# A change to a kernel

A Trainium2 kernel in raw Bass. Each change is traced through the code before it is run; then its result is given, and at the end why.

## The inputs

From the reference program:

~~~python
kernel_name = 'mk_gnn_preln_d1_gnn_r16_673c24'
~~~

The reference program's inputs, by name, type and shape:

~~~text
x: float32 [1024, 512]
src: int32 [16384]
dst: int32 [16384]
L0_gnn_cond: float32 [16, 256, 512]
L0_gnn_bn_w: float32 [512]
L0_gnn_bn_b: float32 [512]
L0_gnn_gcn_in_w: float32 [512, 512]
L0_gnn_gcn_in_b: float32 [512]
L0_gnn_gcn_out_w: float32 [512, 512]
L0_gnn_gcn_out_b: float32 [512]
L0_gnn_Wq: float32 [4, 512, 512]
L0_gnn_Wk: float32 [4, 512, 512]
L0_gnn_Wv: float32 [4, 512, 512]
L0_gnn_Wo: float32 [4, 512, 512]
L0_gnn_ln2_w: float32 [4, 512]
L0_gnn_ln2_b: float32 [4, 512]
L0_gnn_ln3_w: float32 [4, 512]
L0_gnn_ln3_b: float32 [4, 512]
L0_gnn_geglu_w: float32 [4, 512, 4096]
L0_gnn_geglu_b: float32 [4, 4096]
L0_gnn_ffo_w: float32 [4, 2048, 512]
L0_gnn_ffo_b: float32 [4, 512]
~~~

## The kernel

This version passes the check below. Parts that the changes do not touch are left out, as marked.

~~~python
import concourse.bass as bass
from concourse import mybir
from contextlib import ExitStack
def gnn_preln_kernel(
    nc: bass.Bass,
    x: bass.AP,
    src: bass.AP,
    dst: bass.AP,
    condT: bass.AP,
    pieces: bass.AP,
    cols: bass.AP,
    rows: bass.AP,
    out: bass.AP,
):
# ... lines 15 to 22 left out
    P = 128
    N, D = x.shape
    NT, KC = N // P, D // P
    GROUPS = condT.shape[0]
    M = condT.shape[3] // 2
    PAIRS = 4
    E = src.shape[0] * src.shape[1]
    CHUNKS = E // P
    HALF = N // 2
    L = (pieces.shape[0] - 10) // 32
    UNITS = GROUPS * PAIRS
# ... lines 34 to 39 stand in the diff
    FLUSHES = 3
    FLUSH = (CHUNKS + NT - 1) // FLUSHES
# ... lines 42 to 44 left out
    G_FIRST, G_STEP = 15, 14
# ... lines 46 to 54 left out
    with ExitStack() as ctx:
        def sb(name, shape, dt, where=ctx):
            return where.enter_context(nc.sbuf_tensor(name, shape, dt))
# ... lines 58 to 65 stand in the diff
        cols_sb = sb("cols_sb", [P, cols.shape[1]], f32)
        ident = sb("ident", [P, P], f32)
        mhalf = sb("mhalf", [P, NT], f32)
# ... lines 69 to 93 left out
        def overlay(*uses):
            made = []
            for use in uses:
                with ExitStack() as where:
                    made.append([sb(*one, where) for one in use])
            big = max(sum(size(one) for one in use) for use in uses)
            ctx.enter_context(nc.sbuf_tensor(f"room_of_{uses[0][0][0]}", [P, big], mybir.dt.int8))
            return made
        def size(one):
            n = 2 if one[2] in (f16, i16) else 4
# ... lines 104 to 109 stand in the diff
             ("iota1", [P, HALF], f16), ("shift", [P, HALF], f16), ("minus", [P, P], f16),
             ("before", [P, P], f16), ("ones16", [P, P], f16), ("ind", [P, NT, P], f16),
             ("ge", [P, SLOTS], f16), ("per_col", [P, NT], f16), ("need_row", [P, P], f16)],
            [("over_h", [P, 2, 1024], f32), ("raw0", [P, 2, 1024], f32)])
        (w_hi,), (_, pick1, lo_c1, xs_c1), (_, dig_h, xs_a) = overlay(
            [("w_hi", [P, 4, KC, D], f32r)],
            [("over_w", [P, KC, D], f32), ("pick1", [P, NT, PICKS], f32r), ("lo_c1", [P, N], f32r),
             ("xs_c1", [P, D], f32r)],
            [("over_wq_hi", [P, KC, D], f32), ("dig_h", [P, NT, HALF], f32), ("xs_a", [P, NT // 2, D], f32)])
        (w_lo,), (_, dig_l, xs_b) = overlay(
            [("w_lo", [P, 4, KC, D], f32r)],
            [("over_wq_lo", [P, KC, D], f32), ("dig_l", [P, NT, HALF], f32), ("xs_b", [P, NT // 2, D], f32)])
# ... lines 122 to 125 left out
        cond_hi, cond_lo, xT3_hi, xT3_lo = cond[0::2], cond[1::2], xT3[0::2], xT3[1::2]
        (at_lo,), (counts,), (z1, x1), (v_hi, v_lo), (wg_hi, wg_lo) = overlay(
            [("at_lo", [P, NT, N], f32r)],
            [("counts", [P, NT, N], f32)],
            [("z1", [P, NT, D], f32), ("x1", [P, NT, D], f32)],
            [("v_hi", [P, 2, 4, D], f32r), ("v_lo", [P, 2, 4, D], f32r)],
            [("wg_hi", [P, 2, KC, 2, 256], f32r), ("wg_lo", [P, 2, KC, 2, 256], f32r)])
        (x0T,), (oh_s2, oh_d2), (at16,), (xs_2,), (kT_hi, kT_lo, pT), (wf_hi, wf_lo) = overlay(
            [("x0T", [P, KC, N], f32)],
            [("oh_s2", [P, RING, P], f16), ("oh_d2", [P, RING, HALF], f16)],
            [("at16", [P, NT, N], i16)],
            [("xs_2", [P, NT, D], f32)],
            [("kT_hi", [P, 2 * M], f32r), ("kT_lo", [P, 2 * M], f32r),
# ... lines 139 to 147 left out
        (xs_lo,), (z3,), (f1_hi, f1_lo) = overlay(
            [("xs_lo", [P, NT, D], f32r)],
            [("z3", [P, NT, D], f32)],
            [("f1_hi", [P, 2, N], f32r), ("f1_lo", [P, 2, N], f32r)])
# ... lines 152 to 162 left out
        f_hi, f_lo = [f0_hi, f1_hi], [f0_lo, f1_lo]
# ... lines 164 to 197 left out
        ps = ctx.enter_context(nc.psum_tensor("ps", [P, 8, 512], f32))
# ... lines 199 to 205 left out
        stage_in = [sem("stage_in0"), sem("stage_in1")]
# ... lines 207 to 234 left out
        w_hi_ok, w_ok = sem("w_hi_ok"), sem("w_ok")
# ... lines 236 to 245 left out
        o_hi_ok, o_ok, wo_mm, h_att, z3_ok, h_bias = (sem("o_hi_ok"), sem("o_ok"), sem("wo_mm"),
                                                      sem("h_att"), sem("z3_ok"), sem("h_bias"))
        t3_mm, full3_ok, x3_hi_ok, x3_ok = sem("t3_mm"), sem("full3_ok"), sem("x3_hi_ok"), sem("x3_ok")
# ... lines 249 to 254 stand in the diff
            eng.sem_inc(waited, 1)
        def bits(ap):
            return ap.bitcast(f32)
        T3_BANK = [6, 6, 1, 1, 0, 0, 4, 5]
        def step_bank(j, a, s, v):
            return (6, 1)[v] if isinstance(j, int) and (j, a, s) == (0, 0, 0) else 2 * (s % 2) + v
        def attn_place(part, which, half):
# ... lines 262 to 273 stand in the diff
            sp.dma_start(ends_i[:, 1, :], dst).then_inc(ends_in, 16)
            for half in range(2):
                r = slice(half * NT // 2, (half + 1) * NT // 2)
                sp.dma_start(x1[:, r, :], x.rearrange("(t p) d -> p t d", p=P)[:, r, :]).then_inc(x_in[half], 16)
            sp.dma_start(cols_sb[:, :], cols).then_inc(cols_in, 16)
            sp.dma_start(bias_row[:, :], rows[0:1, :].partition_broadcast(P)).then_inc(row_in, 16)
            def piece(n, slot, first=False):
                if not first:
                    sp.wait_ge(w_ok, n - 1)
# ... lines 283 to 301 left out
            sp.wait_ge(c_lo, 2)
            load_raw(1)
            sp.wait_ge(gcn_ok, NT)
            sp.dma_start(bias_row[:, :], rows[1:2, :].partition_broadcast(P)).then_inc(row_in, 16)
            with sp.Fori(0, L) as l:
                with sp.Fori(2, GROUPS) as g:
# ... lines 308 to 324 stand in the diff
            sp.wait_ge(w_ok, FIRST_PIECES + PIECES * L)
            for half, buf in enumerate((xs_a, xs_b)):
                r = slice(half * NT // 2, (half + 1) * NT // 2)
                sp.dma_start(buf[:, :, :], x.rearrange("(t p) d -> p t d", p=P)[:, r, :])\
                  .then_inc(res_in[half], 16)
            for t in range(NT):
                sp.wait_ge(res_ok, t + 1)
                sp.dma_start(out[t * P:(t + 1) * P, :], h[:, t, :]).then_inc(out_done, 16)
            sp.wait_ge(out_done, 16 * NT)
# ... lines 334 to 336 left out
        def _(pool):
# ... lines 338 to 363 left out
            def w_low(n, slot, hi, lo):
                pool.wait_ge(w_hi_ok, n + 1)
                pool.tensor_tensor(lo, stage[:, slot, :], bits(hi), ALU.subtract).then_inc(w_ok, 1)
# ... lines 367 to 371 left out
            for half in range(2):
                part = slice(half * NT // 2, (half + 1) * NT // 2)
# ... lines 374 to 400 left out
            with pool.Fori(0, L) as l:
                norm0 = 2 * NT * l
                def x2_low(g):
                    pool.wait_ge(x2_hi_ok, GROUPS * l + g + 1)
                    pool.tensor_tensor(xT2_lo[:, :, :].rearrange("p k n -> p (k n)"), full[:, 0, :],
                                       bits(xT2_hi[:, :, :].rearrange("p k n -> p (k n)")),
                                       ALU.subtract).then_inc(x2_ok, 1)
# ... lines 408 to 413 left out
                def x3_low(t):
                    r = slice(t % 4 * P, (t % 4 + 1) * P)
# ... lines 416 to 459 stand in the diff
            def w_high(n, slot, place):
                wait_apart(act, stage_in[slot], 8 * n + (16 if slot == 0 else 8))
                act.activation(place, stage[:, slot, :], ACT.Copy).then_inc(w_hi_ok, 1)
            def cond_high(n, slot, part, raw):
                act.activation(cond_hi[slot][:, 2 * part:2 * part + 2, :].rearrange("p k n -> p (k n)"), raw[:, part, :],
                               ACT.Copy).then_inc(c_hi, 1)
            act.wait_ge(col_mm, 1)
            act.activation(per_col[:, :], ps[:, 0, 0:NT], ACT.Copy).then_inc(col_ok, 1)
            act.activation(deg[:, :], ps[:, 0, 0:NT], ACT.Copy).then_inc(col_ok, 1)
# ... lines 469 to 488 left out
            def z1_of(t):
                act.wait_ge(x_rs, 4)
                act.activation(z1[:, t, :], x1[:, t, :], ACT.Identity, scale=x_rstd[:, t:t + 1],
                               bias=x_nm[:, t:t + 1]).then_inc(x0_ok, 1)
# ... lines 493 to 497 left out
            def y_high(k):
                act.wait_ge(bn_ok, 3)
                act.activation(yT_hi[:, k, :], x0T[:, k, :], ACT.Identity, scale=bn[:, k:k + 1],
                               bias=bn[:, KC + k:KC + k + 1]).then_inc(y_hi, 1)
            def y_by_scalar(k):
                act.activation(y_place(k), x0T[:, k, :], ACT.Identity, scale=bn[:, k:k + 1],
                               bias=bn[:, KC + k:KC + k + 1]).then_inc(y_far, 1)
# ... lines 505 to 512 left out
            def sign(c):
                if c >= RING:
                    act.wait_ge(oh_used, c - RING + 1)
                act.activation(oh_d[:, c % RING, 0:SLOTS + 1], iota0[:, :], ACT.Sign, scale=-1.0,
                               bias=chunk[:, c:c + 1])\
# ... lines 518 to 538 left out
            for t in range(NT):
                first = G_FIRST + 1 + G_STEP * t
# ... lines 541 to 596 left out
            with act.Fori(0, L) as l:
# ... lines 598 to 612 left out
                def q_high(g):
                    act.wait_ge(qt_mm, g + 1)
                    for e in range(2):
                        r = slice(64 * e, 64 * e + 64)
                        last = act.activation(
                            qbd_hi[r, :, :, r],
                            ps[r, X_BANK, :].rearrange("d (p b n) -> d p b n", p=PAIRS, b=2), ACT.Copy)
                    last.then_inc(qb_hi_ok, 1)
                def o_high(g):
# ... lines 622 to 638 stand in the diff
                def unit(u, g, p, par, last=False, first=False, opens_last=False):
                    if first:
# ... lines 641 to 643 left out
                    for b in range(2):
                        e = act.activation(pe_[:, b, :], ps[:, S_BANK, b * M:(b + 1) * M], ACT.Exp,
                                           bias=nmx[:, b:b + 1], accum_out=rsum[:, b:b + 1])
# ... lines 647 to 702 left out
                with act.Fori(0, GROUPS // 2 - 1) as i:
                    body(2 * i, 0)
                    body(2 * i + 1, 1)
# ... lines 706 to 745 stand in the diff
                act.wait_ge(hT_mm, t + 1)
                act.activation(yT_hi[:, :, t * P:(t + 1) * P],
                               ps[:, t, :].rearrange("p (k n) -> p k n", n=P), ACT.Copy).then_inc(y_hi, 1)
# ... lines 749 to 762 left out
        def _(dve):
# ... lines 764 to 795 left out
            def x_stats_of(half):
                tiles = range(half * NT // 2, (half + 1) * NT // 2)
# ... lines 798 to 858 left out
            def cond_low(n, slot, part, raw):
                wait_apart(dve, c_hi, 2 * n + part + 1)
                place = slice(2 * part, 2 * part + 2)
                dve.tensor_tensor(cond_lo[slot][:, place, :].rearrange("p k n -> p (k n)"), raw[:, part, :],
                                  bits(cond_hi[slot][:, place, :].rearrange("p k n -> p (k n)")), ALU.subtract)\
                    .then_inc(c_lo, 1)
# ... lines 865 to 867 left out
            def first_w_low(n):
                dve.wait_ge(w_hi_ok, n + 1)
                which = max(FIRST_ORDER[n] - 2, 0) // 2
# ... lines 871 to 1087 left out
            with dve.Fori(0, L) as l:
# ... lines 1089 to 1190 left out
                def up_low(r):
                    n = FIRST_PIECES + PIECES * l + r
                    wait_apart(dve, w_hi_ok, n + 1)
                    dve.tensor_tensor(up_place(1, 0, r), stage[:, r, :], bits(up_place(0, 0, r)), ALU.subtract)\
                        .then_inc(w_ok, 1)
                def x2_low(g):
                    dve.wait_ge(x2_hi_ok, g + 1)
                    dve.tensor_tensor(xT2_lo[:, :, :].rearrange("p k n -> p (k n)"), full[:, 0, :],
                                      bits(xT2_hi[:, :, :].rearrange("p k n -> p (k n)")),
                                      ALU.subtract).then_inc(x2_ok, 1)
                def x3_low(t):
# ... lines 1202 to 1208 stand in the diff
                    for p in range(1, 4):
                        unit(u + p, gg, p, par, last, t=g)
                    if ahead:
# ... lines 1212 to 1234 left out
                    body(2 * i + 1, 1)
                    body(2 * i + 2, 0)
# ... lines 1237 to 1282 stand in the diff
                dve.wait_ge(y_hi, KC + t + 1)
                y_end = slice(t * P, (t + 1) * P)
                dve.tensor_tensor(yT_lo[:, :, y_end], ps[:, t, :].rearrange("p (k n) -> p k n", n=P),
                                  bits(yT_hi[:, :, y_end]), ALU.subtract).then_inc(y_lo, 1)
            gcn_end()
        @block.tensor
        def _(pe):
            def product(bank, steps, first=True, last=True):
                n = len(steps)
                for i, (l_hi, l_lo, r_hi, r_lo) in enumerate(steps):
                    pe.matmul(bank, l_hi, r_hi, start=(first and i == 0), stop=False)
                    pe.matmul(bank, l_hi, r_lo, start=False, stop=False)
                    end = pe.matmul(bank, l_lo, r_hi, start=False, stop=(last and i == n - 1))
                return end
# ... lines 1297 to 1314 left out
            for half in range(2):
                part = slice(4 * half, 4 * half + 4)
# ... lines 1317 to 1469 left out
            with pe.Fori(0, L) as l:
# ... lines 1471 to 1535 left out
                def t3(t):
# ... lines 1537 to 1542 left out
                    last.then_inc(t3_mm, 1)
                def mlp_product(j, a, s, v, r=slice(0, HALF)):
                    half, c = s // 2, s % 2
                    return product(ps[:, step_bank(j, a, s, v), r],
                                   [(wg_hi[:, a, k, v, c * P:(c + 1) * P], wg_lo[:, a, k, v, c * P:(c + 1) * P],
                                     xT3_hi[half][:, k, r], xT3_lo[half][:, k, r]) for k in range(KC)])
                def mlp_step(j, a, s):
# ... lines 1550 to 1555 stand in the diff
                    if opens_last:
                        t3(0)
# ... lines 1558 to 1561 left out
                    if p == 3 and last:
                        pe.wait_ge(w_ok, FIRST_PIECES + PIECES * l + 2)
# ... lines 1564 to 1618 left out
                    body(2 * i + 1, i, 1)
                    body(2 * i + 2, i + 1, 0)
# ... lines 1621 to 1640 stand in the diff
                mlp_product(0, 0, 1, 0, slice(0, 2 * P))
                wo_product(GROUPS * l + GROUPS - 1)
                mlp_product(0, 0, 1, 0, slice(2 * P, HALF))
                mlp_product(0, 0, 1, 1).then_inc(u_mm, 1)
                t3(7)
                pe.wait_ge(x3_ok, 2 + NT * l + 6)
                mlp_product(0, 0, 2, 0, slice(0, 2 * P))
                pe.wait_ge(ff_ok, 32 * l + 1)
                mlp_product(0, 0, 2, 1, slice(0, 2 * P))
                pe.wait_ge(x3_ok, 2 + NT * l + NT)
# ... lines 1651 to 1664 stand in the diff
                    last = pe.transpose(ps[:, t, k * P:(k + 1) * P], h[:, t, k * P:(k + 1) * P], ident[:, :])
                last.then_inc(hT_mm, 1)
            pe.wait_ge(w_ok, FIRST_PIECES + PIECES * L)
# ... lines 1668 to 1671 left out
def _arrays(inputs):
# ... lines 1673 to 1675 left out
    P, L = 128, a["Wq"].shape[0]
    def square(w):
        return list(w.reshape(2, 2, P, D).transpose(0, 2, 1, 3).reshape(2, P, 1024))
    attention = [[square(a[n][l]) for n in ("Wq", "Wk", "Wv", "Wo")] for l in range(L)]
    attention.append([square(a["gcn_out_w"])] * 4)
    pieces = square(a["gcn_in_w"]) + [p for m in attention[0] for p in m]
# ... lines 1682 to 1690 stand in the diff
    rows = np.concatenate([a["gcn_in_b"][None], a["ffo_b"], a["gcn_out_b"][None]])
    return {"x": a["x"], "src": a["src"].reshape(P, -1), "dst": a["dst"].reshape(P, -1), "condT": cond,
# ... lines 1693 to 1708 left out
~~~

## The check

Each version is built for the chip and then run in the instruction-level simulator with its race detector on. The run must end, and the outputs must be finite and agree with the reference within bounds. A version can fail by a data race, a semaphore race, a deadlock, NaN or inf, wrong values, a read of memory that it has not written, or a refusal by the build. The simulator fills memory that was never written with NaN and refuses most reads of bytes that still belong to an earlier tile. The race detector takes semaphore waits and drains, with what follows from them, as order. Queue order serves between TensorE's matmuls and transposes, except in the row-tile case below; on another engine it does not order a compute instruction's write after an earlier compute instruction's read, whatever the distance. It also counts as data races, when nothing orders them, two engines on one PSUM bank and 32-partition quadrant, reads included; two matmuls from different row tiles of one tiling mode into one bank and quadrant; and two Pool instructions in which different Q7 cores both read or both write the same 16 partitions, the cores being counted from each operand's start partition. A wait on an engine's compute instruction covers its earlier compute instructions. Most reads of SBUF or PSUM bytes last written under another tensor's name are refused, padding included.

## Change 1, to the kernel above

~~~diff
--- before.py
+++ after.py
@@ -34,6 +34,10 @@
     MG = 8
     PIECES = 4 * MG
     FIRST_PIECES = 10
+    SETS = 2 * (MG - 1)
+    A11, A12, A22, S1, S2, S3, S4 = range(7)
+    DOWN_PIECE = [2, 6, 10, 14, 18, 22, 25, 28]
+    AHEAD_PIECE = [5, 9, 13, 17, 21, 29, 30, 31]
     FIRST_ORDER = (0, 1, 2, 3, 8, 9, 4, 5, 6, 7)
     COL = {"bn_w": 0, "bn_b": 4, "ln2_w": 8, "ln2_b": 24, "ln3_w": 40, "ln3_b": 56, "geglu_b": 72}
     EPS = 1e-5
@@ -58,8 +62,6 @@
         def sem(name):
             return ctx.enter_context(nc.semaphore(name))
         stage = sb("stage", [P, 2, 1024], f32)
-        oT_hi = sb("oT_hi", [P, PAIRS, P], f32r)
-        oT_lo = sb("oT_lo", [P, PAIRS, P], f32r)
         o_full = sb("o_full", [P, PAIRS, P], f32)
         full = sb("full", [P, 2, D], f32)
         bias_row = sb("bias_row", [P, D], f32)
@@ -104,6 +106,9 @@
             for d in one[1][1:]:
                 n *= d
             return n
+        (oT_hi, oT_lo), (sums_s,) = overlay(
+            [("oT_hi", [P, PAIRS, P], f32r), ("oT_lo", [P, PAIRS, P], f32r)],
+            [("sums_s", [P, 4, 256], f32)])
         (h,), (oh_s, oh_d, iota0, iota1, shift, minus, before, ones16, ind, ge, per_col, need_row), (_, raw0) = overlay(
             [("h", [P, NT, D], f32)],
             [("oh_s", [P, RING, P], f16), ("oh_d", [P, RING, HALF], f16), ("iota0", [P, SLOTS + 1], f16),
@@ -249,6 +254,9 @@
         u_mm, gel_ok, ff_ok, f_hi_ok, f_ok, ffo_mm, h_ffo = (
             sem("u_mm"), sem("gel_ok"), sem("ff_ok"), sem("f_hi_ok"), sem("f_ok"), sem("ffo_mm"),
             sem("h_ffo"))
+        block_mm, p1_ok, sum_ok, s_ok, a_hi_ok = (sem("block_mm"), sem("p1_ok"), sem("sum_ok"), sem("s_ok"),
+                                                  sem("a_hi_ok"))
+        t_ok, t_hi_ok, t_lo_ok = sem("t_ok"), sem("t_hi_ok"), sem("t_lo_ok")
         block = ctx.enter_context(nc.Block())
         def wait_apart(eng, on, value):
             eng.wait_ge(on, value)
@@ -262,12 +270,34 @@
             return (w_hi, w_lo)[part][:, which, 2 * half:2 * half + 2, :].rearrange("p k n -> p (k n)")
         def up_place(part, a, r):
             return (wg_hi, wg_lo)[part][:, a, 2 * r:2 * r + 2].rearrange("p k v n -> p (k v n)")
-        def mlp_place(part, j, a, s):
-            if s == 0:
-                return (wf_hi, wf_lo)[part][:, a].rearrange("p c n -> p (c n)")
-            if s == 3 or (isinstance(j, int) and 2 * j + a == MG - 1):
-                return attn_place(part, j, a)
-            return up_place(part, 1 - a, s - 1)
+        def down_place(part, q):
+            return (wf_hi, wf_lo)[part][:, q % 2].rearrange("p c n -> p (c n)")
+        def set_piece(q, c):
+            return DOWN_PIECE[q - 1] + 1 + c
+        def set_place(part, c):
+            return (wg_hi, wg_lo)[part][:, 1 - c].rearrange("p k v n -> p (k v n)")[:, 0:7 * 256]\
+                .rearrange("p (b n) -> p b n", n=256)
+        def set_banks(q, c):
+            return range(0, 4) if (q + c) % 2 == 0 else range(4, 8)
+        def down_bank(q, t):
+            return 4 + t % 4 if q % 2 == 0 or q == MG - 1 else t % 4
+        def t_place(part, n):
+            w = (w_hi, w_lo)[part]
+            return {1: w[:, 3, 0:2, :], 2: w[:, 3, 2:4, :], 3: w[:, 2, 2:4, :],
+                    4: (xT3_hi, xT3_lo)[part][1][:, 0:2, :]}[n]
+        def x_block(n, tiles):
+            row, col = {11: (0, 0), 12: (0, 1), 21: (1, 0), 22: (1, 1)}[n]
+            return z3[:, 4 * col + tiles.start:4 * col + tiles.stop, 256 * row:256 * row + 256]
+        def t_sum(n, tiles):
+            return x_block({1: 11, 3: 12, 2: 22, 4: 21}[n], tiles)
+        def t_split(part, n, tiles):
+            return t_place(part, n)[:, :, tiles.start * P:tiles.stop * P].rearrange("p k (t n) -> p t k n", n=P)
+        def t_whole(n, tiles):
+            return t_sum(n, tiles).rearrange("p t (k n) -> p t k n", n=P)
+        T_TILES = (slice(0, 3), slice(3, 4))
+        pre = full[:, 0, :]
+        pre_5 = full[:, 1, :]
+        value = o_full[:, :, :].rearrange("p a n -> p (a n)")
         @block.sync
         def _(sp):
             sp.dma_start(ends_i[:, 0, :], src).then_inc(ends_in, 16)
@@ -308,17 +338,20 @@
                     sp.wait_ge(c_lo, 2 * GROUPS * l + 2 * g)
                     load_raw(g)
                 wait_apart(sp, c_lo, 2 * GROUPS * l + 2 * GROUPS)
-                with sp.Fori(0, MG // 2) as j:
-                    for a in range(2):
-                        for r in range(4):
-                            n = FIRST_PIECES + PIECES * l + 8 * j + 4 * a + r
-                            sp.wait_ge(w_ok, n - 1)
-                            sp.dma_start(stage[:, r % 2, :], pieces[n]).then_inc(stage_in[r % 2], 16)
+                for r in range(DOWN_PIECE[MG - 1] + 1):
+                    n = FIRST_PIECES + PIECES * l + r
+                    sp.wait_ge(w_ok, n - 1)
+                    sp.dma_start(stage[:, r % 2, :], pieces[n]).then_inc(stage_in[r % 2], 16)
                 sp.wait_ge(h_bias, GROUPS * l + GROUPS)
                 sp.dma_start(bias_row[:, :], rows[bass.ds(2 + l, 1), :].partition_broadcast(P)).then_inc(row_in, 16)
-                sp.wait_ge(w_ok, FIRST_PIECES + PIECES * l + PIECES)
+                sp.wait_ge(w_ok, FIRST_PIECES + PIECES * l + DOWN_PIECE[MG - 1] + 1)
                 load_raw(0)
                 wait_apart(sp, c_lo, 2 * GROUPS * l + 2 * GROUPS + 2)
+                for r in AHEAD_PIECE[5:]:
+                    n = FIRST_PIECES + PIECES * l + r
+                    sp.wait_ge(w_ok, n - 1)
+                    sp.dma_start(stage[:, r % 2, :], pieces[n]).then_inc(stage_in[r % 2], 16)
+                sp.wait_ge(w_ok, FIRST_PIECES + PIECES * l + PIECES)
                 load_raw(1)
             sp.wait_ge(ffo_mm, 64 * L - NT)
             sp.dma_start(at16b[:, :, :].rearrange("p t n -> p (t n)"), at_s).then_inc(at_in, 16)
@@ -416,44 +449,59 @@
                     pool.wait_ge(x3_hi_ok, NT * l + t + 1)
                     for ks in (slice(0, 2), slice(2, KC)):
                         last = pool.tensor_tensor(xT3_lo[t // 4][:, ks, r],
-                                                  full[:, t % 2, :].rearrange("p (k n) -> p k n", n=P)[:, ks, :],
+                                                  z3[:, t, :].rearrange("p (k n) -> p k n", n=P)[:, ks, :],
                                                   bits(xT3_hi[t // 4][:, ks, r]), ALU.subtract)
                     last.then_inc(x3_ok, 1)
-                def f_low(j, a, s):
-                    half, c = s // 2, s % 2
-                    pool.wait_ge(f_hi_ok, 32 * l + 8 * j + 4 * a + s + 1)
-                    pool.tensor_tensor(f_lo[a][:, c, half * HALF:(half + 1) * HALF], ff[:, s % 2, :],
-                                       bits(f_hi[a][:, c, half * HALF:(half + 1) * HALF]),
+                def f_low(q, s, half, c):
+                    pool.wait_ge(f_hi_ok, 32 * l + 4 * q + s + 1)
+                    pool.tensor_tensor(f_lo[q % 2][:, c, half * HALF:(half + 1) * HALF], ff[:, s % 2, :],
+                                       bits(f_hi[q % 2][:, c, half * HALF:(half + 1) * HALF]),
                                        ALU.subtract).then_inc(f_ok, 1)
-                def weights_low(j, a, s):
-                    w_low(FIRST_PIECES + PIECES * l + 8 * j + 4 * a + 2 + s, s % 2,
-                          mlp_place(0, j, a, s), mlp_place(1, j, a, s))
-                def mlp_step(j, a, s, weights=True):
-                    if weights:
-                        weights_low(j, a, s)
-                    f_low(j, a, s)
-                def mlp_group(j, a, last=False):
-                    for s in range(4):
-                        mlp_step(j, a, s, not (last and s >= 2))
+                def down_low(q):
+                    r = DOWN_PIECE[q]
+                    w_low(FIRST_PIECES + PIECES * l + r, r % 2, down_place(0, q), down_place(1, q))
+                def ahead_low(m):
+                    r = AHEAD_PIECE[m]
+                    w_low(FIRST_PIECES + PIECES * l + r, r % 2, attn_place(0, m // 2, m % 2), attn_place(1, m // 2, m % 2))
+                def set_low(q, c):
+                    r = set_piece(q, c)
+                    hi, lo = set_place(0, c), set_place(1, c)
+                    pool.wait_ge(a_hi_ok, SETS * l + 2 * (q - 1) + c + 1)
+                    pool.tensor_tensor(lo[:, 0:3, :], stage[:, r % 2, 256:1024].rearrange("p (b n) -> p b n", n=256),
+                                       bits(hi[:, 0:3, :]), ALU.subtract)
+                    pool.wait_ge(w_hi_ok, FIRST_PIECES + PIECES * l + r + 1)
+                    pool.tensor_tensor(lo[:, 3:7, :], sums_s[:, :, :], bits(hi[:, 3:7, :]), ALU.subtract).then_inc(w_ok, 1)
                 x3_low(0)
                 x3_low(1)
                 rsqrt(norm0 + 2 * NT - 2)
                 rsqrt(norm0 + 2 * NT - 1)
                 pool.wait_ge(z3_ok, NT * l + NT)
-                weights_low(0, 0, 0)
-                f_low(0, 0, 0)
-                mlp_step(0, 0, 1)
-                mlp_step(0, 0, 2)
-                mlp_step(0, 0, 3)
-                mlp_group(0, 1)
-                with pool.Fori(1, MG // 2 - 1) as j:
-                    mlp_group(j, 0)
-                    mlp_group(j, 1)
-                mlp_group(MG // 2 - 1, 0)
-                mlp_group(MG // 2 - 1, 1, last=True)
+                down_low(0)
+                f_low(0, 0, 0, 0)
+                f_low(0, 1, 0, 1)
+                set_low(1, 0)
+                f_low(0, 2, 1, 0)
+                f_low(0, 3, 1, 1)
+                set_low(1, 1)
+                ahead_low(0)
+                for q in range(1, MG):
+                    down_low(q)
+                    f_low(q, 0, 1, 0)
+                    f_low(q, 1, 0, 0)
+                    if q + 1 < MG:
+                        set_low(q + 1, 0)
+                    f_low(q, 2, 1, 1)
+                    f_low(q, 3, 0, 1)
+                    if q + 1 < MG:
+                        set_low(q + 1, 1)
+                    if q < 5:
+                        ahead_low(q)
+                ahead_low(5)
                 wait_apart(pool, f_ok, 2 + 32 * l + 32)
                 zero_q()
+                ahead_low(6)
                 rsqrt(norm0 + 2 * NT)
+                ahead_low(7)
             xs_split(1, 2)
         @block.scalar
         def _(act):
@@ -622,17 +670,16 @@
                     act.wait_ge(o_part_ok, 2 + PAIRS * g + PAIRS)
                     act.activation(oT_hi[:, :, :], o_full[:, :, :], ACT.Copy).then_inc(o_hi_ok, 1)
                 def x3_high(t):
-                    act.wait_ge(t3_mm, NT * l + t + 1)
-                    wait_apart(act, x3_ok, NT * l + t + 1)
+                    wait_apart(act, t3_mm, NT * l + t + 1)
                     for k in range(KC):
-                        last = act.activation(full[:, t % 2, k * P:(k + 1) * P],
+                        last = act.activation(z3[:, t, k * P:(k + 1) * P],
                                               ps[:, T3_BANK[t], k * P:(k + 1) * P], ACT.Identity,
                                               scale=cols_sb[:, bass.ds(COL["ln3_w"] + KC * l + k, 1)],
                                               bias=cols_sb[:, bass.ds(COL["ln3_b"] + KC * l + k, 1)])
                     last.then_inc(full3_ok, 1)
                     act.wait_ge(full3_ok, NT * l + t + 1)
                     act.activation(xT3_hi[t // 4][:, :, t % 4 * P:(t % 4 + 1) * P],
-                                   full[:, t % 2, :].rearrange("p (k n) -> p k n", n=P), ACT.Copy)\
+                                   z3[:, t, :].rearrange("p (k n) -> p k n", n=P), ACT.Copy)\
                         .then_inc(x3_hi_ok, 1)
                 def up_high(r):
                     w_high(FIRST_PIECES + PIECES * l + r, r, up_place(0, 0, r))
@@ -706,40 +753,103 @@
                 body(GROUPS - 2, 0, ahead=False)
                 body(GROUPS - 1, 1, last=True, ahead=False)
                 o_high(GROUPS * l + GROUPS - 1)
-                def gelu(j, a, s, weights=True):
-                    b = COL["geglu_b"] + 32 * l + 16 + 4 * j + 2 * a + s % 2
-                    wait_apart(act, u_mm, 32 * l + 8 * j + 4 * a + s + 1)
-                    act.activation(gel[:, s % 2, :], ps[:, step_bank(j, a, s, 1), :], ACT.Gelu,
-                                   bias=cols_sb[:, bass.ds(b, 1)]).then_inc(gel_ok, 1)
-                    if weights:
-                        w_high(FIRST_PIECES + PIECES * l + 8 * j + 4 * a + 2 + s, s % 2, mlp_place(0, j, a, s))
-                def f_high(j, a, s):
-                    half, c = s // 2, s % 2
-                    act.wait_ge(ff_ok, 32 * l + 8 * j + 4 * a + s + 1)
-                    act.activation(f_hi[a][:, c, half * HALF:(half + 1) * HALF], ff[:, s % 2, :], ACT.Copy)\
+                def gate_bias(q, c):
+                    return cols_sb[:, bass.ds(COL["geglu_b"] + 32 * l + 16 + 2 * q + c, 1)]
+                def gelu(s):
+                    wait_apart(act, u_mm, 4 * l + s + 1)
+                    act.activation(gel[:, s % 2, :], ps[:, step_bank(0, 0, s, 1), :], ACT.Gelu,
+                                   bias=gate_bias(0, s % 2)).then_inc(gel_ok, 1)
+                def down_high(q):
+                    r = DOWN_PIECE[q]
+                    w_high(FIRST_PIECES + PIECES * l + r, r % 2, down_place(0, q))
+                def ahead_high(m):
+                    r = AHEAD_PIECE[m]
+                    w_high(FIRST_PIECES + PIECES * l + r, r % 2, attn_place(0, m // 2, m % 2))
+                def blocks_high(q, c):
+                    r = set_piece(q, c)
+                    wait_apart(act, stage_in[r % 2], 8 * (FIRST_PIECES + PIECES * l + r) + (16 if r % 2 == 0 else 8))
+                    if q > 1:
+                        act.wait_ge(block_mm, 7 * (SETS * l + 2 * (q - 2) + c + 1))
+                    elif c:
+                        act.wait_ge(u_mm, 4 * l + 4)
+                    act.activation(set_place(0, c)[:, 0:3, :],
+                                   stage[:, r % 2, 256:1024].rearrange("p (b n) -> p b n", n=256), ACT.Copy)\
+                        .then_inc(a_hi_ok, 1)
+                def sums_high(q, c):
+                    act.wait_ge(s_ok, 4 * (SETS * l + 2 * (q - 1) + c + 1))
+                    act.activation(set_place(0, c)[:, 3:7, :], sums_s[:, :, :], ACT.Copy).then_inc(w_hi_ok, 1)
+                def t_high(n, part):
+                    act.wait_ge(t_ok, 8 * l + 4 * part + {1: 1, 3: 2, 2: 3}[n])
+                    act.activation(t_split(0, n, T_TILES[part]), t_whole(n, T_TILES[part]), ACT.Copy).then_inc(t_hi_ok, 1)
+                def t4_high():
+                    act.wait_ge(t_ok, 8 * l + 8)
+                    act.wait_ge(u_mm, 4 * l + 4)
+                    act.activation(t_split(0, 4, slice(0, 4)), t_whole(4, slice(0, 4)), ACT.Copy).then_inc(t_hi_ok, 1)
+                def f_high(q, s, half, c):
+                    act.wait_ge(ff_ok, 32 * l + 4 * q + s + 1)
+                    if q == 1 and s == 0:
+                        act.wait_ge(t_lo_ok, 7 * l + 7)
+                    act.activation(f_hi[q % 2][:, c, half * HALF:(half + 1) * HALF], ff[:, s % 2, :], ACT.Copy)\
                         .then_inc(f_hi_ok, 1)
-                def mlp_step(j, a, s, weights=True):
-                    gelu(j, a, s, weights)
-                    f_high(j, a, s)
-                def mlp_group(j, a, last=False):
-                    for s in range(4):
-                        mlp_step(j, a, s, not (last and s >= 2))
+                def p1_copy(q, c):
+                    n = SETS * l + 2 * (q - 1) + c
+                    wait_apart(act, block_mm, 7 * n + 1)
+                    act.activation(pre, ps[:, set_banks(q, c)[0], :], ACT.Copy).then_inc(p1_ok, 1)
+                def set_gelu(q, c, e):
+                    n = SETS * l + 2 * (q - 1) + c
+                    wait_apart(act, sum_ok, 5 * n + (3, 5)[e])
+                    act.activation(gel[:, e, :], gel[:, e, :], ACT.Gelu, bias=gate_bias(q, c)).then_inc(gel_ok, 1)
                 x3_high(6)
-                gelu(0, 0, 0)
+                gelu(0)
+                down_high(0)
+                t_high(1, 0)
+                t_high(3, 0)
                 x3_high(7)
-                f_high(0, 0, 0)
-                mlp_step(0, 0, 1)
-                mlp_step(0, 0, 2)
-                mlp_step(0, 0, 3)
-                mlp_group(0, 1)
-                with act.Fori(1, MG // 2 - 1) as j:
-                    mlp_group(j, 0)
-                    mlp_group(j, 1)
-                mlp_group(MG // 2 - 1, 0)
-                mlp_group(MG // 2 - 1, 1, last=True)
+                f_high(0, 0, 0, 0)
+                t_high(2, 0)
+                gelu(1)
+                blocks_high(1, 0)
+                f_high(0, 1, 0, 1)
+                for n in (1, 3, 2):
+                    t_high(n, 1)
+                sums_high(1, 0)
+                gelu(2)
+                f_high(0, 2, 1, 0)
+                gelu(3)
+                t4_high()
+                f_high(0, 3, 1, 1)
+                blocks_high(1, 1)
+                p1_copy(1, 0)
+                sums_high(1, 1)
+                ahead_high(0)
+                for q in range(1, MG):
+                    if q > 1:
+                        p1_copy(q, 0)
+                    down_high(q)
+                    set_gelu(q, 0, 0)
+                    f_high(q, 0, 1, 0)
+                    set_gelu(q, 0, 1)
+                    p1_copy(q, 1)
+                    f_high(q, 1, 0, 0)
+                    if q + 1 < MG:
+                        blocks_high(q + 1, 0)
+                    set_gelu(q, 1, 0)
+                    if q + 1 < MG:
+                        sums_high(q + 1, 0)
+                    f_high(q, 2, 1, 1)
+                    set_gelu(q, 1, 1)
+                    f_high(q, 3, 0, 1)
+                    if q + 1 < MG:
+                        blocks_high(q + 1, 1)
+                        sums_high(q + 1, 1)
+                    if q < 5:
+                        ahead_high(q)
+                act.wait_ge(block_mm, 7 * SETS * l + 7 * SETS)
                 raw_here(GROUPS)
                 for part in range(2):
                     cond_high(GROUPS, 0, part, stage)
+                for m in range(5, 8):
+                    ahead_high(m)
             act.wait_ge(w_ok, FIRST_PIECES + PIECES * L)
             act.wait_ge(c_lo, 2 * GROUPS * L + 2)
             for t in range(NT):
@@ -1202,7 +1312,7 @@
                     r = slice(t % 4 * P, (t % 4 + 1) * P)
                     wait_apart(dve, x3_hi_ok, NT * l + t + 1)
                     wait_apart(dve, x3_ok, 2 + NT * l + t)
-                    dve.tensor_tensor(xT3_lo[t // 4][:, :, r], full[:, t % 2, :].rearrange("p (k n) -> p k n", n=P),
+                    dve.tensor_tensor(xT3_lo[t // 4][:, :, r], z3[:, t, :].rearrange("p (k n) -> p k n", n=P),
                                       bits(xT3_hi[t // 4][:, :, r]), ALU.subtract).then_inc(x3_ok, 1)
                 def body(g, par, last=False, ahead=True):
                     u, gg = UNITS * l + PAIRS * g, GROUPS * l + g
@@ -1237,46 +1347,119 @@
                 body(GROUPS - 3, 1)
                 body(GROUPS - 2, 0, ahead=False)
                 body(GROUPS - 1, 1, last=True, ahead=False)
-                def mlp_step(j, a, s):
-                    n = 32 * l + 8 * j + 4 * a + s
-                    c = s % 2
+                def value_bias(q, c):
+                    return cols_sb[:, bass.ds(COL["geglu_b"] + 32 * l + 2 * q + c, 1)]
+                def mlp_step(s):
+                    n = 32 * l + s
                     dve.wait_ge(f_ok, n + 1)
                     dve.wait_ge(gel_ok, n + 1)
-                    dve.scalar_tensor_tensor(
-                        ff[:, s % 2, :], ps[:, step_bank(j, a, s, 0), :],
-                        cols_sb[:, bass.ds(COL["geglu_b"] + 32 * l + 4 * j + 2 * a + c, 1)],
-                        gel[:, s % 2, :], ALU.add, ALU.mult).then_inc(ff_ok, 1)
-                def mlp_add(j, a, last=False):
-                    for t in range(NT):
-                        dve.wait_ge(ffo_mm, 64 * l + 16 * j + 8 * a + t + 1)
-                        dve.tensor_tensor(h[:, t, :], h[:, t, :], ps[:, 4 + t % 4, :], ALU.add)\
+                    dve.scalar_tensor_tensor(ff[:, s % 2, :], ps[:, step_bank(0, 0, s, 0), :], value_bias(0, s % 2),
+                                             gel[:, s % 2, :], ALU.add, ALU.mult).then_inc(ff_ok, 1)
+                def t_sums(part, which):
+                    for n in which:
+                        a, b, after = {1: (12, 11, 0), 3: (22, 12, 0), 2: (22, 11, 1), 4: (21, 22, 3)}[n]
+                        wait_apart(dve, x3_ok, 2 + NT * l + (NT - 1, NT)[part])
+                        if after:
+                            dve.wait_ge(t_ok, 8 * l + 4 * part + after)
+                        dve.tensor_tensor(t_sum(n, T_TILES[part]), x_block(a, T_TILES[part]), x_block(b, T_TILES[part]),
+                                          ALU.subtract).then_inc(t_ok, 1)
+                def t_low(n, part):
+                    wait_apart(dve, t_hi_ok, 7 * l + 3 * part + {1: 1, 3: 2, 2: 3}[n])
+                    dve.tensor_tensor(t_split(1, n, T_TILES[part]), t_whole(n, T_TILES[part]),
+                                      bits(t_split(0, n, T_TILES[part])), ALU.subtract).then_inc(t_lo_ok, 1)
+                def t4_low():
+                    wait_apart(dve, t_hi_ok, 7 * l + 7)
+                    dve.tensor_tensor(t_split(1, 4, slice(0, 4)), t_whole(4, slice(0, 4)),
+                                      bits(t_split(0, 4, slice(0, 4))), ALU.subtract).then_inc(t_lo_ok, 1)
+                def weight_sums(q, c):
+                    r, n = set_piece(q, c), SETS * l + 2 * (q - 1) + c
+                    a21, a11, a12, a22 = (stage[:, r % 2, 256 * m:256 * m + 256] for m in range(4))
+                    s1, s2, s3, s4 = (sums_s[:, m, :] for m in range(4))
+                    before_it = set_piece(q, 0) if c else set_piece(q - 1, 1) if q > 1 else 0
+                    wait_apart(dve, stage_in[r % 2], 8 * (FIRST_PIECES + PIECES * l + r) + (16 if r % 2 == 0 else 8))
+                    dve.wait_ge(w_ok, FIRST_PIECES + PIECES * l + before_it + 1)
+                    dve.tensor_tensor(s1, a21, a22, ALU.add).then_inc(s_ok, 1)
+                    dve.tensor_tensor(s3, a11, a21, ALU.subtract).then_inc(s_ok, 1)
+                    dve.wait_ge(s_ok, 4 * n + 1)
+                    dve.tensor_tensor(s2, s1, a11, ALU.subtract).then_inc(s_ok, 1)
+                    dve.wait_ge(s_ok, 4 * n + 3)
+                    dve.tensor_tensor(s4, a12, s2, ALU.subtract).then_inc(s_ok, 1)
+                def set_first(q, c):
+                    n = SETS * l + 2 * (q - 1) + c
+                    x, y, z, v = set_banks(q, c)
+                    wait_apart(dve, block_mm, 7 * n + 2)
+                    dve.wait_ge(p1_ok, n + 1)
+                    dve.tensor_tensor(pre, ps[:, y, :], pre, ALU.add).then_inc(sum_ok, 1)
+                    dve.wait_ge(block_mm, 7 * n + 3)
+                    dve.wait_ge(sum_ok, 5 * n + 1)
+                    dve.tensor_tensor(pre_5, ps[:, z, :], pre, ALU.add).then_inc(sum_ok, 1)
+                    dve.wait_ge(block_mm, 7 * n + 4)
+                    dve.wait_ge(sum_ok, 5 * n + 2)
+                    dve.tensor_tensor(gel[:, 0, :], ps[:, v, :], pre_5, ALU.add).then_inc(sum_ok, 1)
+                def set_last(q, c):
+                    n, e = SETS * l + 2 * (q - 1) + c, 32 * l + 4 * q + 2 * c
+                    x, y, z, v = set_banks(q, c)
+                    wait_apart(dve, block_mm, 7 * n + 6)
+                    dve.scalar_tensor_tensor(value, ps[:, z, :], value_bias(q, c), pre, ALU.add, ALU.add)\
+                        .then_inc(sum_ok, 1)
+                    dve.wait_ge(f_ok, e + 1)
+                    dve.wait_ge(gel_ok, e + 1)
+                    dve.wait_ge(sum_ok, 5 * n + 4)
+                    dve.tensor_tensor(ff[:, 0, :], value, gel[:, 0, :], ALU.mult).then_inc(ff_ok, 1)
+                    dve.wait_ge(block_mm, 7 * n + 7)
+                    dve.tensor_tensor(gel[:, 1, :], ps[:, v, :], pre, ALU.add).then_inc(sum_ok, 1)
+                    dve.wait_ge(f_ok, e + 2)
+                    dve.wait_ge(gel_ok, e + 2)
+                    dve.scalar_tensor_tensor(ff[:, 1, :], ps[:, x, :], value_bias(q, c), gel[:, 1, :],
+                                             ALU.add, ALU.mult).then_inc(ff_ok, 1)
+                def add_down(q, tiles):
+                    for t in tiles:
+                        dve.wait_ge(ffo_mm, 64 * l + 8 * q + t + 1)
+                        dve.tensor_tensor(h[:, t, :], h[:, t, :], ps[:, down_bank(q, t), :], ALU.add)\
                             .then_inc(h_ffo, 1)
-                        if last and t == 1:
+                        if q == MG - 1 and t == 1:
                             wait_apart(dve, h_ffo, 64 * l + 64 - NT + 1)
                             norm_stats(norm0 + 2 * NT, [h[:, 0, :]])
                 add_bias(NT - 2)
                 x3_low(NT - 2)
+                t_sums(0, (1,))
                 residual(NT - 1, norm0 + 2 * NT - 1)
+                t_sums(0, (3,))
                 z3_of(NT - 1, norm0 + 2 * NT - 1)
-                mlp_step(0, 0, 0)
+                mlp_step(0)
+                t_sums(0, (2, 4))
+                t_low(1, 0)
                 x3_low(NT - 1)
+                t_low(3, 0)
+                mlp_step(1)
+                t_sums(1, (1, 3, 2, 4))
+                t_low(2, 0)
+                weight_sums(1, 0)
+                for n in (1, 3, 2):
+                    t_low(n, 1)
+                mlp_step(2)
                 add_bias(NT - 1)
-                mlp_step(0, 0, 1)
-                mlp_step(0, 0, 2)
-                mlp_step(0, 0, 3)
-                for s in range(4):
-                    mlp_step(0, 1, s)
-                mlp_add(0, 0)
-                with dve.Fori(1, MG // 2) as j:
-                    for s in range(4):
-                        mlp_step(j, 0, s)
-                    mlp_add(j - 1, 1)
-                    for s in range(4):
-                        mlp_step(j, 1, s)
-                    mlp_add(j, 0)
-                for part in range(2):
-                    cond_low(GROUPS * l + GROUPS, 0, part, stage)
-                mlp_add(MG // 2 - 1, 1, last=True)
+                mlp_step(3)
+                t4_low()
+                set_first(1, 0)
+                weight_sums(1, 1)
+                set_last(1, 0)
+                for q in range(1, MG):
+                    if q > 1:
+                        set_first(q, 0)
+                        set_last(q, 0)
+                    set_first(q, 1)
+                    if q + 1 < MG:
+                        weight_sums(q + 1, 0)
+                    set_last(q, 1)
+                    add_down(q - 1, range(2))
+                    if q + 1 < MG:
+                        weight_sums(q + 1, 1)
+                    else:
+                        for part in range(2):
+                            cond_low(GROUPS * l + GROUPS, 0, part, stage)
+                    add_down(q - 1, range(2, NT))
+                add_down(MG - 1, range(NT))
                 wait_apart(dve, h_ffo, 64 * l + 64)
                 z2_of(0, norm0 + 2 * NT, z2_first)
             for t in range(NT):
@@ -1550,6 +1733,46 @@
                     pe.wait_ge(ff_ok, 32 * l + 8 * j + 4 * a + s - 1)
                     mlp_product(j, a, s, 0)
                     mlp_product(j, a, s, 1).then_inc(u_mm, 1)
+                def block_product(bank, a, c, moving, first=True):
+                    hi, lo = set_place(0, c), set_place(1, c)
+                    for n in range(2):
+                        r = slice(n * P, (n + 1) * P)
+                        pe.matmul(ps[:, bank, :], hi[:, a, r], moving[0][:, n, :], start=(first and n == 0), stop=False,
+                                  skip_group_check=True)
+                        pe.matmul(ps[:, bank, :], hi[:, a, r], moving[1][:, n, :], start=False, stop=False,
+                                  skip_group_check=True)
+                        last = pe.matmul(ps[:, bank, :], lo[:, a, r], moving[0][:, n, :], start=False, stop=(n == 1),
+                                         skip_group_check=True)
+                    last.then_inc(block_mm, 1)
+                def moving_t(n):
+                    return t_place(0, n), t_place(1, n)
+                def moving_x(n):
+                    row, col = {11: (0, 0), 21: (1, 0), 22: (1, 1)}[n]
+                    return xT3_hi[col][:, 2 * row:2 * row + 2, :], xT3_lo[col][:, 2 * row:2 * row + 2, :]
+                def set_product(q, c):
+                    n = SETS * l + 2 * (q - 1) + c
+                    x, y, z, v = set_banks(q, c)
+                    pe.wait_ge(w_ok, FIRST_PIECES + PIECES * l + set_piece(q, c) + 1)
+                    if c == 0 and q > 1:
+                        pe.wait_ge(ff_ok, 32 * l + 4 * q)
+                    elif q > 1:
+                        pe.wait_ge(h_ffo, 64 * l + 8 * (q - 1))
+                    elif c:
+                        pe.wait_ge(ff_ok, 32 * l + 4)
+                    block_product(x, A11, c, moving_x(11))
+                    if (q, c) == (1, 0):
+                        pe.wait_ge(t_lo_ok, 7 * l + 6)
+                    block_product(y, S2, c, moving_t(2))
+                    block_product(z, S1, c, moving_t(1))
+                    block_product(v, S3, c, moving_t(3))
+                    pe.wait_ge(p1_ok, n + 1)
+                    block_product(x, A12, c, moving_x(21), first=False)
+                    pe.wait_ge(sum_ok, 5 * n + 2)
+                    block_product(z, S4, c, moving_x(22), first=False)
+                    pe.wait_ge(sum_ok, 5 * n + 3)
+                    if (q, c) == (1, 0):
+                        pe.wait_ge(t_lo_ok, 7 * l + 7)
+                    block_product(v, A22, c, moving_t(4), first=False)
                 def unit(u, g, p, par, last=False, first=False, opens_last=False, group0=False):
                     if not (first or last and p == 3):
                         k_product(u + 1, (p + 1) % 4, par if p < 3 else 1 - par)
@@ -1621,20 +1844,18 @@
                 body(GROUPS - 3, GROUPS // 2 - 2, 1)
                 body(GROUPS - 2, GROUPS // 2 - 1, 0)
                 body(GROUPS - 1, GROUPS // 2 - 1, 1, last=True)
-                def mlp_up(j, a):
-                    pe.wait_ge(w_ok, FIRST_PIECES + PIECES * l + 8 * j + 4 * a + 1)
-                    for s in range(4):
-                        mlp_step(j, a, s)
-                def mlp_down(j, a, first=False):
-                    pe.wait_ge(w_ok, FIRST_PIECES + PIECES * l + 8 * j + 4 * a + 3)
-                    pe.wait_ge(f_ok, 2 + 32 * l + 8 * j + 4 * a + 4)
+                def down_product(q):
+                    pe.wait_ge(w_ok, FIRST_PIECES + PIECES * l + DOWN_PIECE[q] + 1)
+                    pe.wait_ge(f_ok, 2 + 32 * l + 4 * q + 4)
+                    if q < MG - 1:
+                        pe.wait_ge(ff_ok, 32 * l + 4 * q + 6)
                     for t in range(NT):
-                        if not (first and t < 4):
-                            pe.wait_ge(h_ffo, 64 * l + 16 * j + 8 * a + t - 3)
+                        if t >= 4 or q == MG - 1:
+                            pe.wait_ge(h_ffo, 64 * l + 8 * q + t - 3)
                         r = slice(t * P, (t + 1) * P)
-                        product(ps[:, 4 + t % 4, :], [(f_hi[a][:, c, r], f_lo[a][:, c, r],
-                                                       wf_hi[:, a, c, :], wf_lo[:, a, c, :])
-                                                      for c in range(2)]).then_inc(ffo_mm, 1)
+                        product(ps[:, down_bank(q, t), :], [(f_hi[q % 2][:, c, r], f_lo[q % 2][:, c, r],
+                                                             wf_hi[:, q % 2, c, :], wf_lo[:, q % 2, c, :])
+                                                            for c in range(2)]).then_inc(ffo_mm, 1)
                 pe.wait_ge(o_part_ok, 2 + UNITS * l + UNITS - 1)
                 t3(6)
                 mlp_product(0, 0, 0, 1, slice(2 * P, HALF)).then_inc(u_mm, 1)
@@ -1651,14 +1872,11 @@
                 mlp_product(0, 0, 2, 0, slice(2 * P, HALF))
                 mlp_product(0, 0, 2, 1, slice(2 * P, HALF)).then_inc(u_mm, 1)
                 mlp_step(0, 0, 3)
-                mlp_up(0, 1)
-                mlp_down(0, 0, first=True)
-                with pe.Fori(1, MG // 2) as j:
-                    mlp_up(j, 0)
-                    mlp_down(j - 1, 1)
-                    mlp_up(j, 1)
-                    mlp_down(j, 0)
-                mlp_down(MG // 2 - 1, 1)
+                for q in range(1, MG):
+                    for c in range(2):
+                        set_product(q, c)
+                    down_product(q - 1)
+                down_product(MG - 1)
             for t in range(NT):
                 pe.wait_ge(h_ffo, 64 * L - NT + t + 1)
                 for k in range(KC):
@@ -1682,9 +1900,13 @@
     for l in range(L):
         up = a["geglu_w"][l].reshape(2, 2, P, 2, 8, 256).transpose(4, 0, 2, 1, 3, 5).reshape(8, 2, P, 1024)
         down = a["ffo_w"][l].reshape(8, 2, P, D).transpose(0, 2, 1, 3).reshape(8, P, 1024)
+        blocks = a["geglu_w"][l].reshape(2, 2, P, 2, 8, 2, P).transpose(4, 5, 3, 0, 2, 1, 6).reshape(8, 2, 4, P, 256)
+        sets = blocks[:, :, [2, 0, 1, 3]].transpose(0, 1, 3, 2, 4).reshape(8, 2, P, 1024)
+        ahead = [m[r] for m in attention[l + 1] for r in range(2)]
         pieces += [up[0, 0], up[0, 1]]
         for q in range(8):
-            pieces += [down[q], *(up[q + 1] if q < 7 else []), attention[l + 1][q // 2][q % 2]]
+            pieces += [down[q], *(sets[q + 1] if q < 7 else []), *(ahead[q:q + 1] if q < 5 else [])]
+        pieces += ahead[5:]
     cond = a["cond"].reshape(8, 512, 4, P).transpose(0, 3, 2, 1)
     vectors = [a["bn_w"][None], a["bn_b"][None], a["ln2_w"], a["ln2_b"], a["ln3_w"], a["ln3_b"], a["geglu_b"]]
     cols = np.concatenate([v.reshape(-1, P) for v in vectors]).T
~~~

### Trace

1. Hunks in diff order.
 - Constants: piece numbers DOWN_PIECE, AHEAD_PIECE, and SETS = 14.
 - `oT_hi/oT_lo` move into an overlay with `sums_s`; eight semaphores are added (`block_mm` to `t_lo_ok`).
 - Place helpers: `set_place` in wg, `t_place` in w_hi/w_lo places 2 and 3 and in xT3[1], `x_block`/`t_sum` in z3; `pre`, `pre_5`, `value` alias `full` and `o_full`.
 - SP: stage loads by r, with the raw load between pieces 28 and 29.
 - Pool: `x3_low` reads z3; `down_low`, `set_low`, `ahead_low`, `f_low`.
 - ACT: `x3_high` writes z3; gelu, block, sum, T and ahead copies.
 - DVE: T sums, weight sums, `set_first`, `set_last`, `add_down`.
 - PE: `block_product`, `set_product`, `down_product`.
 - Host: new piece order.

2. Do piece numbers match? Host list: up 0, 1; q=0 gives down 2, sets 3 and 4, ahead 5; q=1 gives 6 to 9; q=4 gives 18 to 21; q=5 gives 22, 23, 24; q=6 gives 25, 26, 27; q=7 gives 28; ahead 29, 30, 31. DOWN_PIECE, `set_piece(q, c)` and AHEAD_PIECE agree. The ACT order and the Pool order of `w_hi_ok` and `w_ok` increments follow it: 2, 3, 4, 5, 6, and so on up to 31.

3. Stage slots: n = 10 + 32l + r has the parity of r. A load of n waits `w_ok >= n - 1`, so piece n-2 is finished. For a set, `set_low` increments `w_ok` only after its two subtractions, the second waiting on `w_hi_ok`, which follows `s_ok`. DVE's stage reads are therefore covered.

4. Operands: Pool touches only stage, sums_s, wg, w, ff, f and z3, all SBUF. Each VectorE instruction has one PSUM input. Each block output is 512 fp32, one bank.

5. PSUM for a middle set, (q, c) = (3, 1): parity even, banks 0 to 3; set (3, 0) uses 4 to 7. Before (3, 1), PE waits `h_ffo >= 64l + 16`, so add_down(1) has read its banks. Before (3, 0), PE waits `ff_ok >= 32l + 12`, the end of set (2, 1). `down_product(2)` uses 4 to 7 and waits `ff_ok >= 32l + 14`, which is set (3, 0) finished. The last, `down_product(7)`, waits on `h_ffo` for each tile. These close.

6. T4 and f1. T4 goes to `xT3[1][:, 0:2]`; `t4_high` waits `u_mm >= 4l + 4`, so the group 0 matmuls that read that block are finished, and `moving_x` is used only for 11, 21 and 22. f1 shares z3's bytes; `f_high(1, 0)` waits `t_lo_ok >= 7l + 7`, after every T read. Closed.

7. sums_s over oT: the first write is `weight_sums(1, 0)` on DVE, after `t_sums(1, ...)` waits `x3_ok >= 2 + 8l + 8`. That needs `t3(7)`, which PE issues after `wo_product(GROUPS * l + GROUPS - 1)`; a wait on a PE compute instruction covers its earlier compute instructions. Closed.

8. T1 in w place 3: what was there? `attention` lists "Wq", "Wk", "Wv", "Wo", and `attn_place(part, which, half)` takes that index, so place 3 holds Wo. `t_place` 1 is `w[:, 3, 0:2, :]`. Is the last Wo product finished before `t_high(1, 0)` writes columns 0 to 383 there?
 PE order is `t3(6)`, `mlp_product(0, 0, 0, 1, slice(2 * P, HALF)).then_inc(u_mm, 1)`, `mlp_product(0, 0, 1, 0, slice(0, 2 * P))`, and only then `wo_product(GROUPS * l + GROUPS - 1)`.
 ACT order is `x3_high(6)`, waiting `t3_mm` 7; `gelu(0)`, waiting `u_mm >= 4l + 1`; `down_high(0)`, waiting stage_in; `t_high(1, 0)`, waiting `t_ok >= 8l + 1`. Both PE counts come from before the Wo product.

9. Does `t_ok` 1 bring the missing order? DVE runs `add_bias(NT - 2)`, `x3_low(NT - 2)`, `t_sums(0, (1,))`, then `residual(NT - 1, ...)`. The sum waits `x3_ok >= 2 + 8l + 7`, tile 6's split. The residual of tile 7, which consumes the last Wo product, comes after it. The stage load of piece 2 waits only `w_ok >= 11 + 32l`, an up-weight split. None of these follows the last wo_product, so ACT's write into w_hi place 3 and PE's read of Wo are unordered. The body of wo_product is left out; the names of the four matrices place its weights there.

10. In-place T sums, part 1. `t_sums(1, (1, 3, 2, 4))` on tile slice 3:4:
 - T1 reads block 12, z3[:, 7, 0:256], and writes block 11.
 - T3 writes block 12, `x_block(12)`, having `after` 0: its only wait is `x3_ok`, already met.
 - T2 writes block 22, which T3 read, and waits only `t_ok >= 8l + 5`, which T1 alone meets.
 Does anything order T3's write after T1's read? `wait_apart` is a wait and `eng.sem_inc(waited, 1)`, with no wait on T1. VectorE queue order does not order a write after an earlier read under this check. T4 is better: it waits `after` 3. So two more unordered pairs remain: T1 read against T3 write, and T3 read against T2 write.

11. The same in part 0: T3's write of z3[:, 4:7, 0:256] comes after `residual(NT - 1)`, whose waits are left out and might cover T1. T2 then follows T3 with `t_ok >= 8l + 1`; between them stand `z3_of(7)` and `mlp_step(0)`, whose wait `gel_ok >= 32l + 1` comes from ACT's gelu(0), issued before `t_high(3, 0)`, so it does not show T3 complete.

12. Deadlock: `set_product(1, 0)` waits `t_lo_ok >= 7l + 6`; DVE issues six T lows before `mlp_step(2)`, and they need ACT's six T highs, issued before `gelu(2)`. `t4_high` precedes `f_high(0, 3)`, and its `u_mm` 4 precedes the sets on PE. No cycle appears.

13. Forecast: the counts, banks and algebra appear to close, but the T copies into Wo's place have no wait on the last Wo product, and the in-place T sums rewrite blocks with no wait on the earlier reader. Both are missing orders on every schedule, so a data race report is expected first.

Verdict before the run: it fails with a data race (chance of passing: 13 in 100).

### Result

The version failed with a data race.

~~~text
RaceCondition: Single-core race (core 0)
WRITE(w_hi) without proper synchronization with prior op READ(w_hi) which is PE instruction #2542, but this WRITE is only synchronized with PE instructions through #2527.
Prior Instruction I-10327 :  PE Matmult out=[dt.float32@ps_set+3584:[[4096, 128], [1, 512]]] in=[dt.float32r@w_hi_set+6144:[[8192, 128], [1, 512]], dt.float32r@oT_lo_set:[[512, 128], [1, 128]]] start_tensor_calc=False stop_tensor_calc=False tile_size=(128, 128) tile_position=(0, 0) 
Current Instruction I-2170 : ACT Activation wait:S[t_ok]>=R[Activation_tmp_1710] out=[dt.float32r@w_hi_set+6144:[[8192, 128], [128, 3], [512, 2], [1, 128]]] in=[dt.float32@z3_set:[[4096, 128], [512, 3], [1, 256]], 0, 1, 0] func=ActivationFunctionType.Copy  update:S[t_hi_ok]++1
~~~

## Trying a fix

Steps 8 and 9: ACT's `t_high(1, 0)`, waiting on `t_ok`, writes w_hi at byte 6144; PE #2542 reads there, while ACT follows PE only through #2527. `u_mm` 4l + 2 supplies the missing order. Steps 10 and 11 need waits between T1, T3 and T2.

~~~diff
--- before.py
+++ after.py
@@ -803,4 +803,5 @@
                 gelu(0)
                 down_high(0)
+                wait_apart(act, u_mm, 4 * l + 2)
                 t_high(1, 0)
                 t_high(3, 0)
@@ -1358,5 +1359,5 @@
                 def t_sums(part, which):
                     for n in which:
-                        a, b, after = {1: (12, 11, 0), 3: (22, 12, 0), 2: (22, 11, 1), 4: (21, 22, 3)}[n]
+                        a, b, after = {1: (12, 11, 0), 3: (22, 12, 1), 2: (22, 11, 2), 4: (21, 22, 3)}[n]
                         wait_apart(dve, x3_ok, 2 + NT * l + (NT - 1, NT)[part])
                         if after:
~~~

PE raises `u_mm` to 4l + 2 after the last Wo product and before `t3(7)`, so all later T copies follow that read and no cycle appears: PE needs nothing from the T copies by then. The T sums now wait for each earlier reader through `t_ok`. The new waits add no increments to the counted semaphores. The main risk is another unordered pair in left-out lines that the first report hid. Chance of passing: 70 in 100.

The patched version passed the check.

The run confirms that the reported race is gone and that the `u_mm` wait brings no deadlock; the patched version was not run on a chip. The wait cures the fault, giving up overlap of T1 and T3 copies with PE's next products. A wait on `wo_mm` might serve as well, but the lines that raise it are left out. "at byte 6144" is wrong: it is element 6144. No run tested the `t_sums` hunk alone. By the check's rule that VectorE queue order does not order a write after an earlier read, it gives step 10's pairs an order that they lacked; for part 0, step 11 rests partly on left-out lines.

## Why change 1 failed

The rule comes from the message and the Trainium skill's page "Trainium Architecture — The Big Picture": engines run in parallel, and unsynchronised access to one memory is a real hazard, so an engine's write needs a wait that reaches, directly or through other engines, the last reader on another engine. Before the change, place 3 took only weights for `attn_place` inside the loop over `l`, the first of them after ACT's waits for later matmuls; T1 is a new early writer. A chip could mix T1 into the last Wo product; not run.

The trace in hindsight. The trace forecast the right failure, and by the reported cause: steps 8 and 9 found the pair. Step 10's "So two more unordered pairs remain" follows from the printed waits and the check's rule, but the one race reported is on `w_hi`, and no message names a pair of T sums. The same holds for what step 13 says of those sums. The patched version adds waits there, so its pass settles neither these nor step 11's doubt about part 0. It does bear out step 12 on deadlock for the simulator. Step 8 inferred Wo's place from the order of names, with the body of `wo_product` left out; the message's offset confirms it. Step 4's "only" is false: Pool's `down_low` also works on wf and its `x3_low` on xT3, but these are in SBUF as well. Its "Each VectorE instruction has one PSUM input" is false too: the T sums and weight sums have none. The limit is at most one, so the step's conclusion stands.

To carry over. When a change reuses an operand's space for a new early write, find the last reader in its engine's issue order and, if it is a compute instruction, check that the writer's waits, directly or through other engines, reach a count incremented by it or by a later compute instruction or drain of that engine.
